# Embedding tower: gathered rows, normalised projections, pairwise products, three-layer head

A Trainium2 kernel in raw Bass, and a series of changes to it. Each change is traced through the code, then its result is given.

The kernel takes 512 samples as four blocks of four units, 32 samples to a unit. GpSimd gathers embedding rows into 128-row slots of `g_sb`; TensorE transposes them, forms norm products in `psG`, mixes the scaled rows in `psU`, projects them into the two `psB` banks and takes pairwise products into `psZ`. The scalar and vector engines evacuate each bank, compute square sums, roots and reciprocals, and build `T` and `Zs`; DMA relays then move `Zs` into `Zt` for the linear layer and the hidden layers. The last two blocks run partly in a separate tail with their own banks and counters. All order between engines and DMA queues comes from hand-placed semaphores, many of them counted per unit, half, quarter or block.

## The inputs

The reference program's inputs, by name, type and shape:

~~~text
r_dense_t: float32 [512, 256]
ids: int32 [512, 26]
tbl_0: float32 [1250, 64]
tbl_1: float32 [12500, 64]
tbl_2: float32 [125000, 64]
tbl_3: float32 [12500, 64]
tbl_4: float32 [1250, 64]
tbl_5: float32 [1000, 64]
tbl_6: float32 [12500, 64]
tbl_7: float32 [1250, 64]
tbl_8: float32 [12500, 64]
tbl_9: float32 [125000, 64]
tbl_10: float32 [1000, 64]
tbl_11: float32 [1000, 64]
tbl_12: float32 [1250, 64]
tbl_13: float32 [12500, 64]
tbl_14: float32 [12500, 64]
tbl_15: float32 [12500, 64]
tbl_16: float32 [12500, 64]
tbl_17: float32 [1000, 64]
tbl_18: float32 [1000, 64]
tbl_19: float32 [1250, 64]
tbl_20: float32 [1000, 64]
tbl_21: float32 [125000, 64]
tbl_22: float32 [1000, 64]
tbl_23: float32 [1250, 64]
tbl_24: float32 [1000, 64]
tbl_25: float32 [1000, 64]
W_top1: float32 [768, 512]
b_top1: float32 [512]
W_top2: float32 [512, 256]
b_top2: float32 [256]
W_top3: float32 [256, 1]
L0_rec_Wd: float32 [128, 256]
L0_rec_gd: float32 [128]
L0_rec_bd: float32 [128]
L0_rec_Ws: float32 [128, 64]
L0_rec_gs: float32 [128]
L0_rec_bs: float32 [128]
L0_rec_Wsi: float32 [32, 26]
L0_rec_gsi: float32 [32]
L0_rec_bsi: float32 [32]
L0_rec_Wl: float32 [512, 528]
L0_rec_gl: float32 [512]
L0_rec_bl: float32 [512]
~~~

## The kernel

This version passes the check below. Parts that the changes do not touch are left out, as marked.

~~~python
from contextlib import ExitStack
import concourse.bass as bass
from concourse import mybir
F32 = mybir.dt.float32
I32 = mybir.dt.int32
ALU = mybir.AluOpType
ACT = mybir.ActivationFunctionType
AX = mybir.AxisListType.X
P = 128
BATCH, NSP, DSP = 512, 26, 64
E, PROJ = 128, 32
FLIN, FOUT = 512, 384
DENSE, H1, H2 = 256, 512, 256
EPS = 1e-5
BLOCKS, BU, HS, US = 4, 4, 64, 16
UNITS = BLOCKS * BU
BS = 2 * HS
SLOTS = HS * NSP // P
ALL_SLOTS = BLOCKS * SLOTS
NEW = ((0, 4), (4, 7), (7, 10), (10, 13))
SPAN = 6
KD, KZ, K1, K2 = DENSE // P, FOUT // P, H1 // P, H2 // P
COLS = PROJ + 1
CW = 5
FIRST = [max(1, CW * q) for q in range(7)]
ROWS = [PROJ + 1 - i for i in FIRST]
BASE = [0] + [PROJ + 2 + sum(ROWS[1:q]) for q in range(1, 7)]
KL = BASE[6] + ROWS[6]
EXTRA = PROJ
LAST = BLOCKS - 1
LINEAR = BU + 2
PS = BS // 2
EARLY, ALL = (9, 9, 10), FLIN // P * CW
FIRST_IDS = 2 * NEW[0][1]
NA = PROJ + 2
GQ = 8
WIDTHS = (KD * E, E, P, SLOTS * PROJ, SLOTS * SPAN, 1, PROJ, CW * PROJ, CW, 1, CW, 1, CW, 1,
          K1 + 2 * K2 + 2 * KZ)
SMALL = [sum(WIDTHS[:n]) for n in range(len(WIDTHS) + 1)]
def first_sample(c):
    return P * c // NSP
def pieces(j):
    out = []
    for c in range(SLOTS):
        lo = max(US * j, first_sample(c))
        hi = min(US * j + US - 1, (P * c + P - 1) // NSP)
        if lo <= hi:
            out.append((c, lo, hi + 1))
    return out
def tower(nc, table, ids, small, rows, bs_rows, dense, wl, w1, w2, out):
    with ExitStack() as ctx:
        def sb(name, shape, dt=F32):
            return ctx.enter_context(nc.sbuf_tensor(name, shape, dt))
        def ps(name):
            return ctx.enter_context(nc.psum_tensor(name, [P, 512], F32))
        def sem(name):
            return ctx.enter_context(nc.semaphore(name))
# ... lines 58 to 88 left out
        B = sb("B", [P, 2, US * PROJ])
# ... lines 90 to 101 left out
        w1_g = sb("w1_g", [P, KZ, H1])
        b1_z = sb("b1_z", [P, K1])
        w2_sb = sb("w2_sb", [P, K1, H2])
        xstat = sb("xstat", [P, 4, 6])
        xmv = sb("xmv", [P, 4, 2])
        xsd = sb("xsd", [P, 4])
        xr = sb("xr", [P, 4])
        xn = sb("xn", [P, 4, E])
        xT = sb("xT", [P, BATCH])
        g_sb = sb("g_sb", [P, ALL_SLOTS, P])
        sT = sb("sT", [P, 2, 4 * P])
        prod = sb("prod", [P, 4 * P])
        qA = sb("qA", [P, 8])
        sdA = sb("sdA", [P, 8])
        rA = sb("rA", [P, 8])
        U = sb("U", [P, 2, US * PROJ])
        sqB = sb("sqB", [P, 2, US * PROJ])
        ssB = sb("ssB", [P, 2, US])
        sdB = sb("sdB", [P, 2, US])
        rB = sb("rB", [P, 2, US])
        T = sb("T", [P, 2, 2, US, 2 + PROJ])
        Zs = sb("Zs", [PROJ, 2, 2, 7 * CW, PS])
        Zt = sb("Zt", [P, BLOCKS, 2, CW, PS])
        zT = sb("zT", [P, KZ * BS])
        z_sq = sb("z_sq", [P, FLIN // P * BS])
        zsd = sb("zsd", [P, BS])
        zr = sb("zr", [P, BS])
        hd = sb("hd", [P, K1, BATCH])
        h1 = sb("h1", [P, K1 * BS])
        h1T = sb("h1T", [P, K1 * BS])
        h2T = sb("h2T", [P, K2 * BS])
        h1T_last = sb("h1T_last", [P, K1 * BS])
        h2T_last = sb("h2T_last", [P, K2 * BS])
        y_sb = sb("y_sb", [1, BATCH])
        psT, psG, psU, psZ, psW, psH = ps("psT"), ps("psG"), ps("psU"), ps("psZ"), ps("psW"), ps("psH")
        psB = [ps("psB0"), ps("psB1")]
        psX = psB[0]
        psD = [psW, psH, psW, psH]
        psL, psV, psF, psO, psY = [psZ, psZ, psT, psU], psG, [psH, psB[0], psB[1]], [psU, psT], psG
        psS = [psH, psH, psG]
        psW_third = [psW, psH]
        d_ids, d_more, d_small, d_rows, d_bs, d_dense, d_wl, d_w1d, d_w1, d_w2, d_out = (
            sem(n) for n in ("d_ids", "d_more", "d_small", "d_rows", "d_bs", "d_dense", "d_wl", "d_w1d", "d_w1",
                             "d_w2", "d_out"))
        gathered = [sem(f"gathered{n}") for n in range(ALL_SLOTS)]
        ids_added, more_added = sem("ids_added"), sem("more_added")
        eps_ready, fills = sem("eps_ready"), sem("fills")
        w_prep = sem("w_prep")
        wsT_done, wsT_ready, gram_done, gram_ready = (sem(n) for n in ("wsT_done", "wsT_ready", "gram_done",
                                                                      "gram_ready"))
        wsi_ready, wsum_done, wsum_ready = sem("wsi_ready"), sem("wsum_done"), sem("wsum_ready")
        bias_done, bias_kept, B_added = sem("bias_done"), sem("bias_kept"), sem("B_added")
        x_mul, x_stat, x_sd, x_tr, x_col, xT_ready, x1_done, x1_ready = (
            sem(n) for n in ("x_mul", "x_stat", "x_sd", "x_tr", "x_col", "xT_ready", "x1_done", "x1_ready"))
        am_ready, wl_scaled, m_done, m_kept = sem("am_ready"), sem("wl_scaled"), sem("m_done"), sem("m_kept")
        bz_done, bz_ready, w1_ready = sem("bz_done"), sem("bz_ready"), sem("w1_ready")
        wl_summed, m_prep, m_shift = sem("wl_summed"), sem("m_prep"), sem("m_shift")
        hd_biased = sem("hd_biased")
        hd_done, hd_ready = sem("hd_done"), sem("hd_ready")
        tr_done, sT_ready, G_done, A_mul, A_sum, A_q, A_sd, A_r, s_scaled = (
            sem(n) for n in ("tr_done", "sT_ready", "G_done", "A_mul", "A_sum", "A_q", "A_sd", "A_r", "s_scaled"))
        U_done, U_ready = sem("U_done"), sem("U_ready")
        B_done, B_squared, B_summed, B_sd, B_recip, T_ready = (
            sem(n) for n in ("B_done", "B_squared", "B_summed", "B_sd", "B_recip", "T_ready"))
        x_in, Z_done, Z_kept = sem("x_in"), sem("Z_done"), sem("Z_kept")
        d_zt = [sem(f"d_zt{b}") for b in range(BLOCKS)]
        d_zt_act, d_zt_pool = sem("d_zt_act"), sem("d_zt_pool")
        W_done, zT_ready, W_squared, W_summed, W_sd, W_recip = (
            sem(n) for n in ("W_done", "zT_ready", "W_squared", "W_summed", "W_sd", "W_recip"))
        h1_done, h1_scaled, h1_added, h1_ready, h2_done, h2_ready, y_done, y_copied = (
            sem(n) for n in ("h1_done", "h1_scaled", "h1_added", "h1_ready", "h2_done", "h2_ready", "y_done",
                             "y_copied"))
        W_f, zT_f, sq_f, hd_scaled, h1_f, h1a_f, h1T_f, h2_f = (
            sem(n) for n in ("W_f", "zT_f", "sq_f", "hd_scaled", "h1_f", "h1a_f", "h1T_f", "h2_f"))
        h2T_f = [sem(f"h2T_f{f}") for f in range(K2)]
        def z_places(u, gq):
            b, lo = u // BU, 2 * US * (u % 2) + GQ * gq
            bank = psZ if u < UNITS - 1 else psU
            return (Zs[:, b % 2, u % BU // 2, 0:COLS, lo:lo + GQ],
                    bank[gq * PROJ:(gq + 1) * PROJ, 0:GQ * COLS].rearrange("p (c s) -> p c s", s=GQ))
        def relay(queue, b, q, lo, hi, landed):
            queue.dma_start(Zt[BASE[q]:BASE[q] + ROWS[q], b, lo:hi, :, :],
                            Zs[FIRST[q] - 1:PROJ, b % 2, lo:hi, CW * q:CW * (q + 1), :]).then_inc(landed, 16)
        block = ctx.enter_context(nc.Block())
        @block.sync
        def _(sp):
            sp.dma_start(ids_sb[:, 0:2 * FIRST_IDS], ids[:, 0:2 * FIRST_IDS]).then_inc(d_ids, 16)
            sp.dma_start(small_sb[:, :], small).then_inc(d_small, 16)
            sp.dma_start(ids_sb[:, 2 * FIRST_IDS:], ids[:, 2 * FIRST_IDS:]).then_inc(d_more, 16)
            sp.dma_start(w1_sb[:, KZ:, :], w1[:, KZ:, :]).then_inc(d_w1d, 16)
            sp.wait_ge(gathered[3], 32)
            sp.dma_start(wl_sb[:, :, :], wl).then_inc(d_wl, 16)
            sp.wait_ge(gathered[7], 32)
            sp.dma_start(w1_sb[:, 0:KZ, :], w1[:, 0:KZ, :]).then_inc(d_w1, 16)
            sp.wait_ge(gathered[11], 32)
            sp.dma_start(w2_sb[:, :, :], w2).then_inc(d_w2, 16)
            for b in range(BLOCKS - 1):
                sp.wait_ge(Z_kept, 4 * BU * (b + 1))
                if b == 0:
                    sp.wait_ge(fills, 5)
                for q in range(7):
                    relay(sp, b, q, 0, 2, d_zt[b])
            sp.wait_ge(Z_kept, 4 * (UNITS - 2))
            for q in range(7):
                relay(sp, LAST, q, 0, 1, d_zt[LAST])
            sp.wait_ge(Z_kept, 4 * UNITS)
            for q in (0, 3, 5):
                relay(sp, LAST, q, 1, 2, d_zt[LAST])
            sp.wait_ge(y_copied, BLOCKS)
            sp.dma_start(out.rearrange("b o -> o b"), y_sb[:, :]).then_inc(d_out, 16)
            sp.wait_ge(d_out, 16)
        @block.gpsimd
        def _(pool):
            pool.wait_ge(d_ids, 16)
            pool.tensor_tensor(row_id[:, 0:FIRST_IDS], first_ids[:, 0, :], first_ids[:, 1, :],
                               ALU.add).then_inc(ids_added, 1)
            pool.wait_ge(ids_added, 1)
            for k in range(ALL_SLOTS):
                if 2 * k == FIRST_IDS:
                    pool.wait_ge(more_added, 1)
                for h in range(2):
                    pool.indirect_dma_start(
                        g_sb[:, k, h * DSP:(h + 1) * DSP], None, table,
                        bass.IndirectOffsetOnAxis(row_id[:, 2 * k + h:2 * k + h + 1], 0),
                    ).then_inc(gathered[k], 16)
            pool.wait_ge(Z_kept, 4 * UNITS)
            for q in (2, 6):
                relay(pool, LAST, q, 1, 2, d_zt_pool)
        @block.tensor
        def _(pe):
            def transposes(u):
                b, (lo, hi) = u // BU, NEW[u % BU]
                if u:
                    pe.wait_ge(sT_ready, u)
                for n, c in enumerate(range(lo, hi)):
                    pe.wait_ge(gathered[SLOTS * b + c], 32)
                    mm = pe.transpose(psT[:, n * P:(n + 1) * P], g_sb[:, SLOTS * b + c, :], eye_sb)
                mm.then_inc(tr_done, 1)
            def norms(u):
                lo, hi = NEW[u % BU]
                pe.wait_ge(sT_ready, u + 1)
                if u == 0:
                    pe.wait_ge(gram_ready, 2)
                else:
                    pe.wait_ge(A_mul, u)
                for n in range(hi - lo):
                    mm = pe.matmul(psG[:, n * P:(n + 1) * P], sT[:, u % 2, n * P:(n + 1) * P], gram[:, :],
                                   start=True, stop=True)
                mm.then_inc(G_done, 1)
            def mix(u):
                b, j = u // BU, u % BU
                pe.wait_ge(s_scaled, u + 1)
                if u == 0:
                    pe.wait_ge(wsi_ready, 1)
                    pe.wait_ge(bias_kept, 1)
                else:
                    pe.wait_ge(U_ready, u)
                ps_ = pieces(j)
                for n, (c, lo, hi) in enumerate(ps_):
                    s0 = first_sample(c)
                    mm = pe.matmul(psU[:, (lo - US * j) * PROJ:(hi - US * j) * PROJ], g_sb[:, SLOTS * b + c, :],
                                   wsi_x[:, c, lo - s0:hi - s0, :], start=(n == 0), stop=(n == len(ps_) - 1),
                                   skip_group_check=True)
                mm.then_inc(U_done, 1)
            def project(u):
# ... lines 267 to 277 left out
                for h in range(2):
                    pe.matmul(psB[h][:, :], ws_g[h * DSP:(h + 1) * DSP, :], U[h * DSP:(h + 1) * DSP, u % 2, :],
                              start=not (last and h == 0), stop=True).then_inc(B_done, 1)
            def inner(u):
                pe.wait_ge(x_in, u + 1)
# ... lines 283 to 287 left out
                for quarters in ((0, 1, 2, 3),) if u < UNITS - 1 else ((0, 1), (2, 3)):
                    pe.wait_ge(T_ready, 2 * u + 1 + quarters[-1] // 2)
                    for n in range(GQ):
                        for gq in quarters:
# ... lines 292 to 314 left out
            def variance(b):
                pe.wait_ge(W_squared, b + 1 if b < LAST - 1 else BLOCKS)
                if b == 0:
                    pe.wait_ge(bz_ready, 1)
                elif b < LAST - 1:
                    pe.wait_ge(y_copied, b)
# ... lines 321 to 339 left out
            def third_layer1():
                pe.wait_ge(zT_ready, BLOCKS)
                pe.wait_ge(T_ready, 2 * UNITS)
                for f in range(K1):
                    mm = top1(LAST - 1, f, psB[f // 2][:, f % 2 * BS:(f % 2 + 1) * BS])
                    if f % 2:
                        mm.then_inc(h1_done, 1)
            def third_layer2(k_lo, k_hi):
                for k in range(k_lo, k_hi):
                    pe.wait_ge(h1_ready, LAST + k // 2)
                    for f in range(K2):
                        mm = pe.matmul(psW[:, f * BS:(f + 1) * BS], w2_sb[:, k, f * P:(f + 1) * P],
                                       h1T[:, k * BS:(k + 1) * BS], start=(k == 0 and f == 0),
                                       stop=(k == K1 - 1), skip_group_check=True)
                if k_hi == K1:
                    mm.then_inc(h2_done, 1)
# ... lines 356 to 364 left out
            def output(b):
                pe.wait_ge(h2_ready, b + 1)
                pe.wait_ge(h1_scaled, b + 1)
                for k in range(K2):
                    mm = pe.matmul(psH[0:1, FOUT:FOUT + BS], w3_c[:, k:k + 1], h2T[:, k * BS:(k + 1) * BS],
                                   start=(k == 0), stop=(k == K2 - 1))
                mm.then_inc(y_done, 1)
            def last_linear(f):
                at = f % 2 * BS if f < 2 else 0
                for jj in range(CW):
                    mm = pe.matmul(psL[f][:, at:at + BS], wl_g[0:KL, jj, f * P:(f + 1) * P],
                                   Zt[0:KL, LAST, :, jj, :], start=(jj == 0), stop=(jj == CW - 1))
                mm.then_inc(W_f, 1)
            def last_block():
                pe.wait_ge(d_zt[LAST], 10 * 16)
                pe.wait_ge(d_zt_act, 2 * 16)
                pe.wait_ge(d_zt_pool, 2 * 16)
                pe.wait_ge(Z_kept, 4 * UNITS)
                pe.wait_ge(sT_ready, UNITS)
                last_linear(0)
                third_layer2(2, K1)
                last_linear(1)
                last_linear(2)
                last_linear(3)
                pe.wait_ge(zT_f, KZ)
                top1(LAST, 0, psF[0][:, 0:BS])
                pe.wait_ge(W_sd, LAST)
                for f in range(FLIN // P):
                    pe.wait_ge(sq_f, f + 1)
                    mm = pe.matmul(psV[:, 0:BS], ones_sb[:, :], z_sq[:, f * BS:(f + 1) * BS], start=(f == 0),
                                   stop=(f == FLIN // P - 1))
                mm.then_inc(W_summed, 1)
                top1(LAST, 1, psF[0][:, BS:2 * BS]).then_inc(h1_f, 1)
                pe.wait_ge(h1_scaled, BLOCKS)
                top1(LAST, 2, psF[1][:, 0:BS]).then_inc(h1_f, 1)
                top1(LAST, 3, psF[2][:, 0:BS]).then_inc(h1_f, 1)
                pe.wait_ge(W_sd, BLOCKS)
                for f in range(K2):
                    pe.matmul(psO[f][:, 0:BS], bs_sb[0:1, E + f * P:E + (f + 1) * P], zsd[0:1, :], start=True,
                              stop=False)
                for k in range(K1):
                    pe.wait_ge(h1T_f, max(k, 1))
                    for f in range(K2):
                        mm = pe.matmul(psO[f][:, 0:BS], w2_sb[:, k, f * P:(f + 1) * P],
                                       h1T_last[:, k * BS:(k + 1) * BS], start=False, stop=(k == K1 - 1))
                        if k == K1 - 1:
                            mm.then_inc(h2_f, 1)
                pe.wait_ge(h2_ready, LAST)
                for k in range(K2):
                    mm = pe.matmul(psZ[0:1, 0:BS], w3_c[:, k:k + 1], h2T[:, k * BS:(k + 1) * BS],
                                   start=(k == 0), stop=(k == K2 - 1))
                mm.then_inc(y_done, 1)
                for k in range(K2):
                    pe.wait_ge(h2T_f[k], 1)
                    mm = pe.matmul(psY[0:1, 0:BS], w3_c[:, k:k + 1], h2T_last[:, k * BS:(k + 1) * BS],
                                   start=(k == 0), stop=(k == K2 - 1))
                mm.then_inc(y_done, 1)
# ... lines 422 to 453 left out
            def x_sum():
                pe.wait_ge(xT_ready, 1)
                pe.wait_ge(hd_ready, 4)
                pe.matmul(psH[EXTRA:EXTRA + 2, :], ones2[:, :], xT[:, :], start=True, stop=True).then_inc(x1_done, 1)
            pe.wait_ge(d_small, 16)
            pe.wait_ge(w_prep, 2)
# ... lines 460 to 466 left out
            pe.wait_ge(wsT_ready, 1)
            pe.matmul(psG[:, 0:P], wsT[:, :], wsT[:, :], start=True, stop=True).then_inc(gram_done, 1)
            pe.wait_ge(w_prep, 5)
            pe.matmul(psU[0:1, 0:PROJ], sel_sb, wsi_c[:, 0, :], start=True, stop=True).then_inc(wsum_done, 1)
# ... lines 471 to 479 left out
            def step(t):
                b, j = (t - LINEAR) // BU, (t - LINEAR) % BU
                late = 0 <= b < LAST
                mix(t)
                if t + 1 < UNITS:
                    transposes(t + 1)
                project(t)
                if t + 1 < UNITS:
                    norms(t + 1)
                if late and j == 1 and t < UNITS - 1:
                    linear(b, EARLY[b], ALL)
                if t:
                    inner(t - 1)
                if t == UNITS - 1:
                    linear(b, EARLY[b], ALL)
                if t == 0:
                    dense_part(3)
                if t == 1:
                    x_sum()
                    shift_part(0, 2)
                if t == 2:
                    shift_part(2, CW)
                if t == 3:
                    bias_part()
                if late and j == 0:
                    if b:
                        output(b - 1)
                    linear(b, 0, EARLY[b])
                if late and j == 1 and t < UNITS - 1:
                    variance(b)
                if late and j == 2:
                    layer1(b)
                if late and j == 3:
                    layer2(b)
# ... lines 514 to 521 left out
        def _(act):
            def rows_out(u):
                lo, hi = NEW[u % BU]
                act.wait_ge(tr_done, u + 1)
                if u >= 2:
                    act.wait_ge(G_done, u - 1)
                act.activation(sT[:, u % 2, 0:(hi - lo) * P], psT[:, 0:(hi - lo) * P], ACT.Copy).then_inc(sT_ready, 1)
# ... lines 529 to 534 left out
            def keep_u(u):
                act.wait_ge(U_done, u + 1)
                if u >= 2:
                    act.wait_ge(B_done, 2 * (u - 1))
                act.activation(U[:, u % 2, :], psU[:, :], ACT.Copy).then_inc(U_ready, 1)
            def squares_b(u, h):
                if u == UNITS - 1 and h == 0:
                    act.wait_ge(B_done, 2 * u + 1)
                    at = psB[0][:, :]
                else:
                    act.wait_ge(B_added, min(2 * u + h + 1, 2 * UNITS - 1))
                    at = B[:, h, :]
                if u:
                    act.wait_ge(B_summed, 2 * (u - 1) + h + 1)
                act.activation(sqB[:, h, :], at, ACT.Square).then_inc(B_squared, 1)
            def deviation_b(u, h):
                act.wait_ge(B_summed, 2 * u + h + 1)
                if u:
                    act.wait_ge(B_recip, 2 * (u - 1) + h + 1)
                act.activation(sdB[:, h, :], ssB[:, h, :], ACT.Sqrt, bias=eps_c[:, :],
                               scale=1.0 / PROJ).then_inc(B_sd, 1)
# ... lines 556 to 564 left out
            def keep_z(u, gq):
                b, j = u // BU, u % BU
                act.wait_ge(Z_done, 4 * u + gq + 1)
                if j == 0 and gq == 0:
                    if b == 0:
                        act.wait_ge(fills, 5)
                    if b >= 2:
                        act.wait_ge(d_zt[b - 2], 7 * 16)
                to, product = z_places(u, gq)
                act.activation(to, product, ACT.Copy).then_inc(Z_kept, 1)
            def squares_w(b):
                act.wait_ge(W_done, b + 1)
                if b:
                    act.wait_ge(W_summed, b)
                act.activation(z_sq[:, :], psW[:, :], ACT.Square).then_inc(W_squared, 1)
            def third_squares(g):
                if g == 0:
                    act.wait_ge(zT_ready, LAST)
                    act.wait_ge(W_summed, LAST - 1)
                act.wait_ge(W_done, LAST + g)
                act.activation(z_sq[:, 2 * g * BS:2 * (g + 1) * BS], psW_third[g][:, 0:2 * BS],
                               ACT.Square).then_inc(W_squared, 1)
            def deviation_w(b):
                act.wait_ge(W_summed, b + 1)
                if b:
                    act.wait_ge(W_recip, b)
                bank = psS[b] if b < LAST else psV
                act.activation(zsd[:, :], bank[:, 0:BS], ACT.Sqrt, bias=eps_c[:, :], scale=1.0 / FLIN).then_inc(W_sd, 1)
            def relu1(b):
                act.wait_ge(h1_added, b + 1)
                if b:
                    act.wait_ge(h2_done, b)
                act.activation(h1T[:, :], h1[:, :], ACT.Relu).then_inc(h1_ready, 1)
            def relu2(b):
                act.wait_ge(h2_done, b + 1)
                if b:
                    act.wait_ge(y_done, b)
                for f in range(K2):
                    last = act.activation(h2T[:, f * BS:(f + 1) * BS], psW[:, f * BS:(f + 1) * BS], ACT.Relu,
                                          bias=b2_c[:, f:f + 1])
                last.then_inc(h2_ready, 1)
            act.wait_ge(d_ids, 16)
            act.dma_start(dense_sb[:, :, :], dense).then_inc(d_dense, 16)
            act.dma_start(rows_sb[:, :], rows.broadcast_to([P, rows.shape[1]])).then_inc(d_rows, 16)
            act.dma_start(bs_sb[:, :], bs_rows).then_inc(d_bs, 16)
            act.wait_ge(eps_ready, 1)
# ... lines 611 to 617 left out
            def keep_hd(f):
                act.wait_ge(hd_done, f + 1)
                act.activation(hd[:, f, :], psD[f][:, :], ACT.Copy).then_inc(hd_ready, 1)
            def prepare(t):
                if t == 1:
                    act.wait_ge(d_wl, 16)
                for jj in {1: (0, 1), 2: (2, 3), 3: (4,)}.get(t, ()):
                    act.activation(wl_g[:, jj, :], wl_sb[:, jj, :], ACT.Identity,
                                   accum_out=wl_sum[:, jj:jj + 1]).then_inc(wl_summed, 1)
                if t == 4:
                    act.wait_ge(w_prep, 7)
                for jj in {4: (0, 1), 5: (2, 3), 6: (4,)}.get(t, ()):
                    act.activation(wl_g[:, jj, :], wl_sb[:, jj, :], ACT.Identity, bias=wl_off[:, jj:jj + 1],
                                   scale=gg[:, jj:jj + 1]).then_inc(wl_scaled, 1)
                if t == 6:
                    act.wait_ge(m_shift, 1)
                    act.wait_ge(wl_scaled, CW)
                    act.activation(wl_g[0:NA, 0, :], psW[0:NA, :], ACT.Identity, bias=m_off[0:NA, :],
                                   scale=g_i[0:NA, :]).then_inc(m_kept, 1)
                if t == 7:
                    act.wait_ge(hd_ready, K1)
                    act.wait_ge(bz_ready, 1)
                for f in {7: (0, 1), 8: (2, 3)}.get(t, ()):
                    act.activation(hd[:, f, :], hd[:, f, :], ACT.Identity, bias=b1_z[:, f:f + 1]).then_inc(hd_biased, 1)
            keep_hd(0)
            keep_hd(1)
            rows_out(0)
            act.wait_ge(x_tr, 1)
            act.activation(xT[:, :], psB[0][:, :], ACT.Copy).then_inc(xT_ready, 1)
            deviation_a(0)
            keep_hd(2)
            def step(t):
                b, j = (t - LINEAR) // BU, (t - LINEAR) % BU
                late = 0 <= b < LAST
                if late and j == 0 and b:
                    relu2(b - 1)
                if late and j == 2:
                    deviation_w(b)
                keep_u(t)
                if t + 1 < UNITS:
                    rows_out(t + 1)
                else:
                    third_squares(0)
                prepare(t)
                if late and j == 3:
                    relu1(b)
                squares_b(t, 0)
                squares_b(t, 1)
                enter_x(t)
                if t + 1 < UNITS:
                    deviation_a(t + 1)
                if late and j == 1 and t < UNITS - 1:
                    squares_w(b)
                if 0 < t < UNITS - 1:
                    keep_z(t - 1, 0)
                deviation_b(t, 0)
                if t == UNITS - 1:
                    keep_z(t - 1, 0)
                    deviation_b(t, 1)
                    third_squares(1)
                    keep_z(t - 1, 1)
                    keep_z(t - 1, 2)
                elif t:
                    keep_z(t - 1, 1)
                    keep_z(t - 1, 2)
                    deviation_b(t, 1)
                    keep_z(t - 1, 3)
                else:
                    deviation_b(t, 1)
                if t == 0:
                    keep_hd(3)
                if t == 1:
                    act.wait_ge(x1_done, 1)
                    act.wait_ge(fills, 5)
                    act.activation(Zt[EXTRA:EXTRA + 2, :, :, 0, :],
                                   psH[EXTRA:EXTRA + 2, :].rearrange("p (b h s) -> p b h s", b=BLOCKS, h=2),
                                   ACT.Identity, bias=one_row[EXTRA:EXTRA + 2, :]).then_inc(x1_ready, 1)
            for t in range(UNITS):
                step(t)
            keep_z(UNITS - 1, 0)
            keep_z(UNITS - 1, 1)
            act.wait_ge(Z_kept, 4 * UNITS)
            for q in (1, 4):
                relay(act, LAST, q, 1, 2, d_zt_act)
            deviation_w(LAST - 1)
            for g in range(2):
                act.wait_ge(h1_added, LAST + g)
                act.wait_ge(h2_done, LAST - 1)
                act.activation(h1T[:, 2 * g * BS:2 * (g + 1) * BS], h1[:, 2 * g * BS:2 * (g + 1) * BS],
                               ACT.Relu).then_inc(h1_ready, 1)
            act.wait_ge(W_summed, LAST)
            act.wait_ge(zT_f, 2)
            act.activation(z_sq[:, 0:2 * BS], psZ[:, 0:2 * BS], ACT.Square).then_inc(sq_f, 2)
            act.wait_ge(zT_f, 3)
            act.activation(z_sq[:, 2 * BS:3 * BS], psT[:, 0:BS], ACT.Square).then_inc(sq_f, 1)
            relu2(LAST - 1)
            act.wait_ge(W_f, 4)
            act.activation(z_sq[:, 3 * BS:4 * BS], psU[:, 0:BS], ACT.Square).then_inc(sq_f, 1)
            deviation_w(LAST)
            for n, (lo, hi) in enumerate(((0, 2), (2, 3), (3, 4))):
                act.wait_ge(h1a_f, n + 1)
                act.activation(h1T_last[:, lo * BS:hi * BS], h1[:, lo * BS:hi * BS], ACT.Relu).then_inc(h1T_f, 1)
            act.wait_ge(h2_f, 1)
            act.activation(h2T_last[:, 0:BS], psO[0][:, 0:BS], ACT.Relu).then_inc(h2T_f[0], 1)
        @block.vector
        def _(dve):
            def mult_a(u):
                b, (lo, hi) = u // BU, NEW[u % BU]
                n = hi - lo
                dve.wait_ge(G_done, u + 1)
                dve.tensor_tensor(prod[:, 0:n * P], psG[:, 0:n * P],
                                  g_sb[:, SLOTS * b + lo:SLOTS * b + hi, :].rearrange("p k d -> p (k d)"),
                                  ALU.mult).then_inc(A_mul, 1)
            def sums_a(u):
                n = NEW[u % BU][1] - NEW[u % BU][0]
                dve.wait_ge(A_mul, u + 1)
                dve.tensor_reduce(qA[:, 0:2 * n], prod[:, 0:n * P].rearrange("p (m d) -> p m d", d=DSP), AX,
                                  ALU.add).then_inc(A_sum, 1)
                dve.wait_ge(A_sum, u + 1)
                dve.tensor_scalar(qA[:, 0:2 * n], qA[:, 0:2 * n], 0.0, None, ALU.max).then_inc(A_q, 1)
            def recip_a(u):
                n = NEW[u % BU][1] - NEW[u % BU][0]
                dve.wait_ge(A_sd, u + 1)
                dve.reciprocal(rA[:, 0:2 * n], sdA[:, 0:2 * n]).then_inc(A_r, 1)
            def scale_a(u):
                b, (lo, hi) = u // BU, NEW[u % BU]
# ... lines 744 to 748 left out
            def add_b(u, h):
                dve.wait_ge(B_done, 2 * u + h + 1)
                if u:
                    dve.wait_ge(T_ready, 2 * (u - 1) + h + 1)
                dve.tensor_tensor(B[:, h, :].rearrange("p (s j) -> p s j", j=PROJ),
                                  psB[h][:, :].rearrange("p (s j) -> p s j", j=PROJ),
                                  bias[:, :].rearrange("p (o j) -> p o j", o=1).broadcast_to([P, US, PROJ]),
                                  ALU.add).then_inc(B_added, 1)
            def sums_b(u, h):
                dve.wait_ge(B_squared, 2 * u + h + 1)
                dve.tensor_reduce(ssB[:, h, :], sqB[:, h, :].rearrange("p (s j) -> p s j", j=PROJ), AX,
                                  ALU.add).then_inc(B_summed, 1)
            def recip_b(u, h):
                dve.wait_ge(B_sd, 2 * u + h + 1)
                dve.reciprocal(rB[:, h, :], sdB[:, h, :]).then_inc(B_recip, 1)
            def norm_b(u, h):
                dve.wait_ge(B_recip, 2 * u + h + 1)
                if u >= 2:
                    dve.wait_ge(Z_done, 4 * (u - 1))
                at = psB[0][:, :] if u == UNITS - 1 and h == 0 else B[:, h, :]
                dve.tensor_tensor(T[:, u % 2, h, :, 2:], at.rearrange("p (s j) -> p s j", j=PROJ),
                                  rB[:, h, :].rearrange("p (s o) -> p s o", o=1).broadcast_to([P, US, PROJ]),
                                  ALU.mult).then_inc(T_ready, 1)
            def keep_zT(b):
                dve.wait_ge(W_squared, b + 1)
                if b:
                    dve.wait_ge(h1_done, b)
                dve.tensor_copy(zT[:, :], psW[:, 0:FOUT]).then_inc(zT_ready, 1)
            def recip_w(b):
                dve.wait_ge(W_sd, b + 1)
                if b:
                    dve.wait_ge(h1_scaled, b)
                dve.reciprocal(zr[:, :], zsd[:, :]).then_inc(W_recip, 1)
            def scale_h1(b):
                dve.wait_ge(W_recip, b + 1)
# ... lines 784 to 790 left out
            def add_hd(b):
                dve.wait_ge(h1_scaled, b + 1)
                if b == 0:
                    dve.wait_ge(hd_biased, K1)
                h = h1[:, :].rearrange("p (f s) -> p f s", f=K1)
                dve.tensor_tensor(h, h, hd[:, :, b * BS:(b + 1) * BS], ALU.add).then_inc(h1_added, 1)
            def third_zT(g):
                if g == 0:
                    dve.wait_ge(W_done, LAST)
                    dve.wait_ge(h1_done, LAST - 1)
                    dve.tensor_copy(zT[:, 0:2 * BS], psW_third[0][:, 0:2 * BS]).then_inc(zT_ready, 1)
                else:
                    dve.wait_ge(W_squared, BLOCKS)
                    dve.tensor_copy(zT[:, 2 * BS:3 * BS], psW_third[1][:, 0:BS]).then_inc(zT_ready, 1)
            def third_scale_h1():
                dve.wait_ge(W_recip, LAST)
                dve.wait_ge(h1_ready, LAST - 1)
                for g in range(2):
                    h = h1[:, 2 * g * BS:2 * (g + 1) * BS].rearrange("p (f s) -> p f s", f=2)
                    dve.wait_ge(h1_done, LAST + g)
                    dve.tensor_tensor(h, psB[g][:, 0:2 * BS].rearrange("p (f s) -> p f s", f=2),
                                      zr[:, :].rearrange("p (o s) -> p o s", o=1).broadcast_to([P, 2, BS]),
                                      ALU.mult).then_inc(h1_scaled, 1)
                    dve.wait_ge(h1_scaled, LAST + g)
                    dve.tensor_tensor(h, h, hd[:, 2 * g:2 * (g + 1), (LAST - 1) * BS:LAST * BS],
                                      ALU.add).then_inc(h1_added, 1)
            def last_block():
                dve.wait_ge(W_f, 2)
                dve.tensor_copy(zT[:, 0:2 * BS], psZ[:, 0:2 * BS]).then_inc(zT_f, 2)
                dve.wait_ge(W_f, 3)
                dve.tensor_copy(zT[:, 2 * BS:3 * BS], psT[:, 0:BS]).then_inc(zT_f, 1)
                dve.wait_ge(W_sd, BLOCKS)
                for g in range(2):
                    h = hd[:, 2 * g:2 * (g + 1), LAST * BS:]
                    dve.tensor_tensor(h, h, zsd[:, :].rearrange("p (o s) -> p o s", o=1).broadcast_to([P, 2, BS]),
                                      ALU.mult).then_inc(hd_scaled, 1)
                dve.wait_ge(h1_ready, BLOCKS)
                for n, (lo, hi) in enumerate(((0, 2), (2, 3), (3, 4))):
                    dve.wait_ge(hd_scaled, 1 if n == 0 else 2)
                    dve.wait_ge(h1_f, n + 1)
                    dve.tensor_tensor(h1[:, lo * BS:hi * BS].rearrange("p (f s) -> p f s", f=hi - lo),
                                      psF[n][:, 0:(hi - lo) * BS].rearrange("p (f s) -> p f s", f=hi - lo),
                                      hd[:, lo:hi, LAST * BS:], ALU.add).then_inc(h1a_f, 1)
                dve.reciprocal(part[:, :], zsd[0:1, :]).then_inc(W_recip, 1)
                dve.wait_ge(h2_f, 2)
                dve.tensor_scalar(h2T_last[:, BS:2 * BS], psO[1][:, 0:BS], 0.0, None, ALU.max).then_inc(h2T_f[1], 1)
                dve.wait_ge(y_done, LAST)
                dve.tensor_copy(y_sb[:, (LAST - 1) * BS:LAST * BS], psZ[0:1, 0:BS]).then_inc(y_copied, 1)
                dve.wait_ge(W_recip, BLOCKS)
                dve.wait_ge(y_done, BLOCKS)
                dve.tensor_tensor(y_sb[:, LAST * BS:], psY[0:1, 0:BS], part[:, :], ALU.mult).then_inc(y_copied, 1)
            def copy_y(b):
                dve.wait_ge(y_done, b + 1)
                dve.tensor_copy(y_sb[:, b * BS:(b + 1) * BS],
                                psH[0:1, FOUT:FOUT + BS]).then_inc(y_copied, 1)
            dve.memset(eps_c[:, :], EPS).then_inc(eps_ready, 1)
            dve.memset(ones2[:, 0:1], 1.0).then_inc(fills, 1)
# ... lines 848 to 854 left out
            dve.tensor_tensor(row_id[:, FIRST_IDS:], more_ids[:, 0, :], more_ids[:, 1, :],
                              ALU.add).then_inc(more_added, 1)
            dve.wait_ge(d_small, 16)
            dve.tensor_reduce(ws_mean[:, :], ws_sb, AX, ALU.add).then_inc(w_prep, 1)
            dve.wait_ge(w_prep, 1)
            dve.scalar_tensor_tensor(out=ws_c[:, :], in0=ws_mean[:, :].broadcast_to([P, E]), scalar=-1.0 / E,
                                     in1=ws_sb, op0=ALU.mult, op1=ALU.add).then_inc(w_prep, 1)
            wsi = wsi_f.rearrange("p (c j) -> p c j", c=SLOTS)
            dve.tensor_reduce(wsi_sum[:, :], wsi, AX, ALU.add).then_inc(w_prep, 1)
            dve.wait_ge(d_rows, 16)
            dve.wait_ge(w_prep, 3)
# ... lines 866 to 883 left out
            for h in range(2):
                hs = slice(h * DSP, (h + 1) * DSP)
                dve.tensor_copy(gram[hs, hs], psG[hs, hs]).then_inc(gram_ready, 1)
            dve.wait_ge(x_stat, 1)
            for s in range(4):
# ... lines 889 to 893 left out
            dve.wait_ge(x_sd, 1)
            dve.reciprocal(xr[:, :], xsd[:, :]).then_inc(x_stat, 1)
            dve.wait_ge(x_stat, 3)
            for s in range(4):
# ... lines 898 to 901 left out
            dve.tensor_tensor(xn[:, :, :], xn[:, :, :],
                              gd_b.rearrange("p (o e) -> p o e", o=1).broadcast_to([P, 4, E]), ALU.mult).then_inc(x_stat, 1)
            dve.wait_ge(x_stat, 5)
            dve.tensor_tensor(xn[:, :, :], xn[:, :, :],
                              bd_b.rearrange("p (o e) -> p o e", o=1).broadcast_to([P, 4, E]), ALU.add).then_inc(x_col, 1)
            dve.wait_ge(bias_done, 1)
            dve.tensor_copy(bias[:, :], psU[:, 0:PROJ]).then_inc(bias_kept, 1)
# ... lines 909 to 918 left out
            for jj in range(CW):
                last = dve.scalar_tensor_tensor(out=am[:, jj, 0:PROJ], in0=one_i, scalar=b_j[:, jj:jj + 1],
                                                in1=dj[:, jj, :], op0=ALU.mult, op1=ALU.add)
            last.then_inc(am_ready, 1)
            def step(t):
                b, j = (t - LINEAR) // BU, (t - LINEAR) % BU
                late = 0 <= b < LAST
                if late and j == 2:
                    recip_w(b)
                if late and j == 3:
                    scale_h1(b)
                    add_hd(b)
                if t == UNITS - 1:
                    third_zT(0)
                if t == 3:
                    dve.wait_ge(m_done, 1)
                    dve.bn_stats(mstat[0:NA, :], psW[0:NA, :]).then_inc(m_prep, 1)
                    dve.wait_ge(m_prep, 1)
                    dve.bn_aggr(mmv[0:NA, :], mstat[0:NA, :]).then_inc(m_prep, 1)
                    dve.wait_ge(m_prep, 2)
                    dve.tensor_scalar(m_off[0:NA, :], mmv[0:NA, 0:1], -1.0, g_i[0:NA, :], ALU.mult,
                                      ALU.mult).then_inc(m_shift, 1)
                if t == 4:
                    dve.wait_ge(bz_done, 1)
                    dve.tensor_tensor(b1_z[:, :], psH[:, 0:K1], b1_c, ALU.add).then_inc(bz_ready, 1)
                if t < UNITS - 1:
                    add_b(t, 0)
                add_b(t, 1)
                if t + 1 < UNITS:
                    mult_a(t + 1)
                    sums_a(t + 1)
                if late and j == 0 and b:
                    copy_y(b - 1)
                sums_b(t, 0)
# ... lines 953 to 981 left out
def kernel(**inputs):
# ... lines 983 to 987 left out
    def chunks(a):
        a = a.reshape(BLOCKS, BU, 2, US, NSP).transpose(0, 2, 1, 3, 4).reshape(BLOCKS, 2, SLOTS, P)
        return np.ascontiguousarray(a.transpose(3, 0, 2, 1).reshape(P, 2 * ALL_SLOTS))
    def on_partitions(a):
        return np.ascontiguousarray(a.reshape(-1, P, a.shape[1]).transpose(1, 0, 2))
    def full(a):
        return np.concatenate([a, np.zeros((P - a.shape[0], a.shape[1]), a.dtype)])
# ... lines 995 to 1043 left out
    args = [nc.dram_tensor(f"in_{n}", a.shape, mybir.dt.from_np(a.dtype), kind="ExternalInput").ap()
            for n, a in arrays.items()]
    out = nc.dram_tensor("out_y", (BATCH, 1), F32, kind="ExternalOutput").ap()
# ... lines 1047 to 1050 left out
~~~

## The check

Each version is built for the chip and then run in the instruction-level simulator with its race detector on. The run must end, and the outputs must be finite and agree with the reference within bounds. A version can fail by a data race (a PSUM bank conflict among them), a semaphore race, a deadlock, NaN or inf, wrong values, a read of memory that it has not written, or a refusal by the build. The simulator fills memory that was never written with NaN and refuses most reads of bytes that still belong to an earlier tile.

## Change 1, to the kernel above

~~~diff
--- before.py
+++ after.py
@@ -113,12 +113,11 @@
         prod = sb("prod", [P, 4 * P])
         qA = sb("qA", [P, 8])
         sdA = sb("sdA", [P, 8])
-        rA = sb("rA", [P, 8])
         U = sb("U", [P, 2, US * PROJ])
         sqB = sb("sqB", [P, 2, US * PROJ])
         ssB = sb("ssB", [P, 2, US])
         sdB = sb("sdB", [P, 2, US])
-        rB = sb("rB", [P, 2, US])
+        rB_last = sb("rB_last", [P, US])
         T = sb("T", [P, 2, 2, US, 2 + PROJ])
         Zs = sb("Zs", [PROJ, 2, 2, 7 * CW, PS])
         Zt = sb("Zt", [P, BLOCKS, 2, CW, PS])
@@ -136,6 +135,8 @@
         psT, psG, psU, psZ, psW, psH = ps("psT"), ps("psG"), ps("psU"), ps("psZ"), ps("psW"), ps("psH")
         psB = [ps("psB0"), ps("psB1")]
         psX = psB[0]
+        rB = psZ[:, 3 * P:3 * P + 2 * US].rearrange("p (h s) -> p h s", h=2)
+        rA = psZ[:, 3 * P + 2 * US:3 * P + 2 * US + 8]
         psD = [psW, psH, psW, psH]
         psL, psV, psF, psO, psY = [psZ, psZ, psT, psU], psG, [psH, psB[0], psB[1]], [psU, psT], psG
         psS = [psH, psH, psG]
@@ -760,14 +761,15 @@
                                   ALU.add).then_inc(B_summed, 1)
             def recip_b(u, h):
                 dve.wait_ge(B_sd, 2 * u + h + 1)
-                dve.reciprocal(rB[:, h, :], sdB[:, h, :]).then_inc(B_recip, 1)
+                r = rB_last[:, :] if u == UNITS - 1 and h == 0 else rB[:, h, :]
+                dve.reciprocal(r, sdB[:, h, :]).then_inc(B_recip, 1)
             def norm_b(u, h):
                 dve.wait_ge(B_recip, 2 * u + h + 1)
                 if u >= 2:
                     dve.wait_ge(Z_done, 4 * (u - 1))
-                at = psB[0][:, :] if u == UNITS - 1 and h == 0 else B[:, h, :]
+                at, r = (psB[0][:, :], rB_last[:, :]) if u == UNITS - 1 and h == 0 else (B[:, h, :], rB[:, h, :])
                 dve.tensor_tensor(T[:, u % 2, h, :, 2:], at.rearrange("p (s j) -> p s j", j=PROJ),
-                                  rB[:, h, :].rearrange("p (s o) -> p s o", o=1).broadcast_to([P, US, PROJ]),
+                                  r.rearrange("p (s o) -> p s o", o=1).broadcast_to([P, US, PROJ]),
                                   ALU.mult).then_inc(T_ready, 1)
             def keep_zT(b):
                 dve.wait_ge(W_squared, b + 1)
~~~

The change drops the SBUF tensors `rA` and `rB`, makes both views of `psZ` from column `3 * P` on, and gives the last unit's first half a new SBUF tensor `rB_last`. Two things are to be checked: whether every Vector access to `rA` and `rB` is ordered against the `inner` matmuls that write `psZ`, and whether no `tensor_tensor` takes two PSUM inputs.

`recip_a(u)` writes `rA[:, 0:2 * n]`, now columns from 416 on of `psZ`, on 128 partitions, behind one wait: `dve.wait_ge(A_sd, u + 1)`. `z_places` puts the products of every unit but the last in columns 0 to 263 of the same 2 KiB bank, one 32-partition quadrant per quarter. On the tensor queue `step(1)` issues `norms(2)` and then `inner(0)`. `recip_a(2)` needs `norms(2)`, through `mult_a(2)` and `sums_a(2)`, but no count of `Z_done`: the scalar `step(1)` places `deviation_a(t + 1)` ahead of `keep_z(t - 1, 0)`, and `norm_b` waits on `Z_done` only for `u >= 2`. The reciprocal can therefore write while `inner(0)` writes. The Trainium skill's page on PSUM states that two engines in one bank and quadrant collide even at disjoint columns.

At the second place `norm_b` pairs `psB[0]` with `rB_last` in SBUF, or `B` in SBUF with `rB` in PSUM. One PSUM input each, so `norm_b` holds; the unordered writes to `psZ` remain.

Verdict: it fails with a data race.

Result: the version failed with a data race.

~~~text
PsumBankConflict: PSUM bank conflict (core 0): DVE WRITE(psZ) and the earlier PE WRITE(psZ) both use PSUM bank 3, partitions 0-31, and nothing orders them: the earlier instruction is PE instruction #85 and engine DVE is only synchronized with PE instructions through #56. Two engines may not access one 2048-byte PSUM bank within the same 32-partition quadrant at the same time, reads included and whether or not their bytes overlap (here partitions 0-31 on PE and 0-127 on DVE): the bank is one single-ported RAM per partition and the hardware does not arbitrate. On trn2 the NEFF runs to completion and NRT reports TRAINIUM_NC_ERROR_TYPE_PSUM_COLLISION (NRT_EXEC_COMPLETED_WITH_ERR, code 1004), a colliding read can return corrupted data and a colliding Activation or DVE write is mostly dropped; measured for every pairing of a PE write, an Activation read or write and a DVE read or write in one block, clean across quadrants and across banks. Order the two with a semaphore wait, or put them on different banks. (neuron-cc's scheduler fences such pairs, in a pass concourse does not run; Tile serializes the accesses to each PSUM bank.)
[cut]
~~~

## Change 2, to the kernel above

~~~diff
--- before.py
+++ after.py
@@ -376,13 +376,13 @@
                                    Zt[0:KL, LAST, :, jj, :], start=(jj == 0), stop=(jj == CW - 1))
                 mm.then_inc(W_f, 1)
             def last_block():
+                third_layer2(2, K1)
                 pe.wait_ge(d_zt[LAST], 10 * 16)
-                pe.wait_ge(d_zt_act, 2 * 16)
-                pe.wait_ge(d_zt_pool, 2 * 16)
+                pe.wait_ge(d_zt_act, 16)
+                pe.wait_ge(d_zt_pool, 3 * 16)
                 pe.wait_ge(Z_kept, 4 * UNITS)
                 pe.wait_ge(sT_ready, UNITS)
                 last_linear(0)
-                third_layer2(2, K1)
                 last_linear(1)
                 last_linear(2)
                 last_linear(3)
~~~

The change moves `third_layer2(2, K1)` to the head of the tensor engine's `last_block` and sets its waits to 16 on `d_zt_act` and 48 on `d_zt_pool`. Two things are to be checked: whether nothing that `third_layer2` waits for depends on work queued after it, and whether the two waits match the relays that the scalar and gpsimd queues issue on `d_zt_act` and `d_zt_pool`.

`third_layer2(2, K1)` waits for `h1_ready` at `LAST + k // 2`, which is 4. `relu1(0)` and `relu1(1)` give 2, and `for g in range(2)` in the scalar tail gives two more, after `h1_added` 3 and 4. Those rest on `h1_done` from `third_layer1`, which `last_block` does not call. The only matmuls now behind the moved call that stood before it are `last_linear(0)`, one `W_f` increment; the printed `W_f` waits ask for 2, 3 and 4. This place holds.

The scalar queue issues two relays on `d_zt_act`, `q` 1 and 4, 16 each. `pe.wait_ge(d_zt_act, 16)` can be met by either one or by parts of both: the Trainium skill's DMA page says that transfers in flight on one semaphore fill each other's counts. `last_linear(0)` reads `Zt[0:KL, ...]`, 127 rows that include both relays' rows, so some may be stale.

gpsimd issues only two relays, 32, against `pe.wait_ge(d_zt_pool, 3 * 16)`, which can never pass. That wait is queued after the ambiguous one, which is therefore met first.

Verdict: it fails with a semaphore race.

Result: the version failed with a semaphore race.

~~~text
SemaphoreRace: PE (I-1582) waits for semaphore $223 d_zt_act >= 16, which can be met by Activation (I-2210) (incremented it to 16) and also by Activation (I-2211) (incremented it to 32): on hardware the wait may pass after either.
~~~

## Change 3, to the kernel above

~~~diff
--- before.py
+++ after.py
@@ -113,12 +113,11 @@
         prod = sb("prod", [P, 4 * P])
         qA = sb("qA", [P, 8])
         sdA = sb("sdA", [P, 8])
-        rA = sb("rA", [P, 8])
         U = sb("U", [P, 2, US * PROJ])
         sqB = sb("sqB", [P, 2, US * PROJ])
         ssB = sb("ssB", [P, 2, US])
         sdB = sb("sdB", [P, 2, US])
-        rB = sb("rB", [P, 2, US])
+        rB_last = sb("rB_last", [P, US])
         T = sb("T", [P, 2, 2, US, 2 + PROJ])
         Zs = sb("Zs", [PROJ, 2, 2, 7 * CW, PS])
         Zt = sb("Zt", [P, BLOCKS, 2, CW, PS])
@@ -136,6 +135,7 @@
         psT, psG, psU, psZ, psW, psH = ps("psT"), ps("psG"), ps("psU"), ps("psZ"), ps("psW"), ps("psH")
         psB = [ps("psB0"), ps("psB1")]
         psX = psB[0]
+        rA, rB = psG[:, 0:8], psG[:, 8:8 + 2 * US].rearrange("p (h s) -> p h s", h=2)
         psD = [psW, psH, psW, psH]
         psL, psV, psF, psO, psY = [psZ, psZ, psT, psU], psG, [psH, psB[0], psB[1]], [psU, psT], psG
         psS = [psH, psH, psG]
@@ -244,6 +244,8 @@
                     pe.wait_ge(gram_ready, 2)
                 else:
                     pe.wait_ge(A_mul, u)
+                if u >= 2:
+                    pe.wait_ge(T_ready, 2 * (u - 1))
                 for n in range(hi - lo):
                     mm = pe.matmul(psG[:, n * P:(n + 1) * P], sT[:, u % 2, n * P:(n + 1) * P], gram[:, :],
                                    start=True, stop=True)
@@ -765,9 +767,9 @@
                 dve.wait_ge(B_recip, 2 * u + h + 1)
                 if u >= 2:
                     dve.wait_ge(Z_done, 4 * (u - 1))
-                at = psB[0][:, :] if u == UNITS - 1 and h == 0 else B[:, h, :]
+                at, r = (psB[0][:, :], rB_last[:, :]) if u == UNITS - 1 and h == 0 else (B[:, h, :], rB[:, h, :])
                 dve.tensor_tensor(T[:, u % 2, h, :, 2:], at.rearrange("p (s j) -> p s j", j=PROJ),
-                                  rB[:, h, :].rearrange("p (s o) -> p s o", o=1).broadcast_to([P, US, PROJ]),
+                                  r.rearrange("p (s o) -> p s o", o=1).broadcast_to([P, US, PROJ]),
                                   ALU.mult).then_inc(T_ready, 1)
             def keep_zT(b):
                 dve.wait_ge(W_squared, b + 1)
~~~

The change makes `rA` and `rB` views of `psG`, adds a `T_ready` wait to `norms`, and lets `norm_b` read a new SBUF tensor `rB_last` for the last unit's first half. Two things are to be checked: whether `rB_last` holds that half's reciprocals when `norm_b` reads it, and whether every read of `rA` and `rB` ends before `norms` overwrites `psG`.

`recip_b(u, h)` still ends in `dve.reciprocal(rB[:, h, :], sdB[:, h, :])` for every unit, so for unit 15, half 0 the 16 reciprocals go to columns 8 to 23 of `psG` and `B_recip` reaches 31. `norm_b(15, 0)` waits for exactly that 31 and passes. It then picks `(psB[0][:, :], rB_last[:, :])`. The diff names `rB_last` twice, in its declaration `sb("rB_last", [P, US])` and in this read; no line of the diff writes it. All 128 by 16 elements are unwritten memory when the multiply reads them, and the semaphore count vouches for a different buffer.

For the second place, `mix(u - 1)` waits for `s_scaled` at `u` before `norms(u)` on the tensor queue, which ends the reads of `rA`. The wait for `T_ready` at `2 * (u - 1)` ends both reads of `rB` by `norm_b(u - 2)`, and `rB` of unit `u - 1` is filled only after `mult_a(u)`. That place holds. The last unit's first half of `T` is still computed from memory nobody filled.

Verdict: it reads memory that it has not written, or goes out of bounds.

Result: the version read memory that it had not written, or went out of bounds.

~~~text
RuntimeError: Attempt to read data for sbuf tensor rB_last (id: 57) accessed memory that's uninitialized
~~~

## Change 4, to the kernel above

This one passes the check and is taken as given; later changes start from it.

~~~diff
--- before.py
+++ after.py
@@ -113,12 +113,11 @@
         prod = sb("prod", [P, 4 * P])
         qA = sb("qA", [P, 8])
         sdA = sb("sdA", [P, 8])
-        rA = sb("rA", [P, 8])
         U = sb("U", [P, 2, US * PROJ])
         sqB = sb("sqB", [P, 2, US * PROJ])
         ssB = sb("ssB", [P, 2, US])
         sdB = sb("sdB", [P, 2, US])
-        rB = sb("rB", [P, 2, US])
+        rB_last = sb("rB_last", [P, US])
         T = sb("T", [P, 2, 2, US, 2 + PROJ])
         Zs = sb("Zs", [PROJ, 2, 2, 7 * CW, PS])
         Zt = sb("Zt", [P, BLOCKS, 2, CW, PS])
@@ -136,6 +135,7 @@
         psT, psG, psU, psZ, psW, psH = ps("psT"), ps("psG"), ps("psU"), ps("psZ"), ps("psW"), ps("psH")
         psB = [ps("psB0"), ps("psB1")]
         psX = psB[0]
+        rA, rB = psG[:, 0:8], psG[:, 8:8 + 2 * US].rearrange("p (h s) -> p h s", h=2)
         psD = [psW, psH, psW, psH]
         psL, psV, psF, psO, psY = [psZ, psZ, psT, psU], psG, [psH, psB[0], psB[1]], [psU, psT], psG
         psS = [psH, psH, psG]
@@ -244,6 +244,8 @@
                     pe.wait_ge(gram_ready, 2)
                 else:
                     pe.wait_ge(A_mul, u)
+                if u >= 2:
+                    pe.wait_ge(T_ready, 2 * (u - 1))
                 for n in range(hi - lo):
                     mm = pe.matmul(psG[:, n * P:(n + 1) * P], sT[:, u % 2, n * P:(n + 1) * P], gram[:, :],
                                    start=True, stop=True)
@@ -760,14 +762,15 @@
                                   ALU.add).then_inc(B_summed, 1)
             def recip_b(u, h):
                 dve.wait_ge(B_sd, 2 * u + h + 1)
-                dve.reciprocal(rB[:, h, :], sdB[:, h, :]).then_inc(B_recip, 1)
+                r = rB_last[:, :] if u == UNITS - 1 and h == 0 else rB[:, h, :]
+                dve.reciprocal(r, sdB[:, h, :]).then_inc(B_recip, 1)
             def norm_b(u, h):
                 dve.wait_ge(B_recip, 2 * u + h + 1)
                 if u >= 2:
                     dve.wait_ge(Z_done, 4 * (u - 1))
-                at = psB[0][:, :] if u == UNITS - 1 and h == 0 else B[:, h, :]
+                at, r = (psB[0][:, :], rB_last[:, :]) if u == UNITS - 1 and h == 0 else (B[:, h, :], rB[:, h, :])
                 dve.tensor_tensor(T[:, u % 2, h, :, 2:], at.rearrange("p (s j) -> p s j", j=PROJ),
-                                  rB[:, h, :].rearrange("p (s o) -> p s o", o=1).broadcast_to([P, US, PROJ]),
+                                  r.rearrange("p (s o) -> p s o", o=1).broadcast_to([P, US, PROJ]),
                                   ALU.mult).then_inc(T_ready, 1)
             def keep_zT(b):
                 dve.wait_ge(W_squared, b + 1)
~~~

## Change 5, on top of change 4

~~~diff
--- before.py
+++ after.py
@@ -244,8 +244,6 @@
                     pe.wait_ge(gram_ready, 2)
                 else:
                     pe.wait_ge(A_mul, u)
-                if u >= 2:
-                    pe.wait_ge(T_ready, 2 * (u - 1))
                 for n in range(hi - lo):
                     mm = pe.matmul(psG[:, n * P:(n + 1) * P], sT[:, u % 2, n * P:(n + 1) * P], gram[:, :],
                                    start=True, stop=True)
~~~

The change removes from `norms` the wait on `T_ready` that applied from the third unit on, leaving `rA` and `rB` in `psG`. Two things are to be checked: whether some remaining wait orders the reads of `rB` by `norm_b(u - 2)` before `norms(u)` writes `psG`, and whether the reads of `rA` by `scale_a(u - 1)` are likewise finished by then.

`rB[:, 1, :]` is columns 24 to 39 of `psG`, and `norms(2)` writes columns 0 to 383 there. `norm_b(0, 1)` reads those columns and increments only `T_ready`. `norms(2)` keeps waits for `sT_ready` 3 and `A_mul` 2. `A_mul` reaches 2 with `mult_a(1)`, which the vector `step(0)` places before `sums_b(0, 0)`, so before unit 0's `rB` is filled. `rows_out(2)` gives `sT_ready` 3 after `tr_done` and `G_done`; the scalar wait on `B_recip` in `deviation_b(1, 0)` is queued later. `mix(1)` waits for `s_scaled` 2 and `U_ready` 1, which do not count `norm_b`; the place of `scale_a(1)` in the vector `step` and most of `project` are left out. The tensor queue's wait for unit 0's `T_ready` sits in `inner(0)`, issued after `norms(2)` in `step(1)`. The matmul can thus write the bank while `norm_b(0, 1)` reads it.

For `rA`, `mix(1)` needs `s_scaled` at 2, the count of `scale_a(1)`, and precedes `norms(2)` on the queue, so that place holds. The read of `rB` stays exposed: it shares the bank with the matmul, and its very columns are overwritten.

Verdict: it fails with a data race.

Result: the version failed with a data race.

~~~text
PsumBankConflict: PSUM bank conflict (core 0): PE WRITE(psG) and the earlier DVE READ(psG) both use PSUM bank 1, partitions 0-31, and nothing orders them: the earlier instruction is DVE instruction #72 and engine PE is only synchronized with DVE instructions through #68. Two engines may not access one 2048-byte PSUM bank within the same 32-partition quadrant at the same time, reads included and whether or not their bytes overlap (here partitions 0-127 on DVE and 0-127 on PE): the bank is one single-ported RAM per partition and the hardware does not arbitrate. On trn2 the NEFF runs to completion and NRT reports TRAINIUM_NC_ERROR_TYPE_PSUM_COLLISION (NRT_EXEC_COMPLETED_WITH_ERR, code 1004), a colliding read can return corrupted data and a colliding Activation or DVE write is mostly dropped; measured for every pairing of a PE write, an Activation read or write and a DVE read or write in one block, clean across quadrants and across banks. Order the two with a semaphore wait, or put them on different banks. (neuron-cc's scheduler fences such pairs, in a pass concourse does not run; Tile serializes the accesses to each PSUM bank.)
[cut]
~~~

## Change 6, on top of change 4

~~~diff
--- before.py
+++ after.py
@@ -37,6 +37,8 @@
 WIDTHS = (KD * E, E, P, SLOTS * PROJ, SLOTS * SPAN, 1, PROJ, CW * PROJ, CW, 1, CW, 1, CW, 1,
           K1 + 2 * K2 + 2 * KZ)
 SMALL = [sum(WIDTHS[:n]) for n in range(len(WIDTHS) + 1)]
+def behind(u):
+    return u % BU == 0
 def first_sample(c):
     return P * c // NSP
 def pieces(j):
@@ -171,6 +173,7 @@
         h1_done, h1_scaled, h1_added, h1_ready, h2_done, h2_ready, y_done, y_copied = (
             sem(n) for n in ("h1_done", "h1_scaled", "h1_added", "h1_ready", "h2_done", "h2_ready", "y_done",
                              "y_copied"))
+        sq_added = sem("sq_added")
         W_f, zT_f, sq_f, hd_scaled, h1_f, h1a_f, h1T_f, h2_f = (
             sem(n) for n in ("W_f", "zT_f", "sq_f", "hd_scaled", "h1_f", "h1a_f", "h1T_f", "h2_f"))
         h2T_f = [sem(f"h2T_f{f}") for f in range(K2)]
@@ -225,7 +228,7 @@
                         bass.IndirectOffsetOnAxis(row_id[:, 2 * k + h:2 * k + h + 1], 0),
                     ).then_inc(gathered[k], 16)
             pool.wait_ge(Z_kept, 4 * UNITS)
-            for q in (2, 6):
+            for q in (2, 4, 6):
                 relay(pool, LAST, q, 1, 2, d_zt_pool)
         @block.tensor
         def _(pe):
@@ -378,13 +381,13 @@
                                    Zt[0:KL, LAST, :, jj, :], start=(jj == 0), stop=(jj == CW - 1))
                 mm.then_inc(W_f, 1)
             def last_block():
+                third_layer2(2, K1)
                 pe.wait_ge(d_zt[LAST], 10 * 16)
-                pe.wait_ge(d_zt_act, 2 * 16)
-                pe.wait_ge(d_zt_pool, 2 * 16)
+                pe.wait_ge(d_zt_act, 16)
+                pe.wait_ge(d_zt_pool, 3 * 16)
                 pe.wait_ge(Z_kept, 4 * UNITS)
                 pe.wait_ge(sT_ready, UNITS)
                 last_linear(0)
-                third_layer2(2, K1)
                 last_linear(1)
                 last_linear(2)
                 last_linear(3)
@@ -656,11 +659,14 @@
                 if late and j == 2:
                     deviation_w(b)
                 keep_u(t)
-                if t + 1 < UNITS:
+                if t + 1 < UNITS and behind(t + 1):
+                    prepare(t)
                     rows_out(t + 1)
+                elif t + 1 < UNITS:
+                    rows_out(t + 1)
+                    prepare(t)
                 else:
                     third_squares(0)
-                prepare(t)
                 if late and j == 3:
                     relu1(b)
                 squares_b(t, 0)
@@ -698,10 +704,9 @@
                 step(t)
             keep_z(UNITS - 1, 0)
             keep_z(UNITS - 1, 1)
+            deviation_w(LAST - 1)
             act.wait_ge(Z_kept, 4 * UNITS)
-            for q in (1, 4):
-                relay(act, LAST, q, 1, 2, d_zt_act)
-            deviation_w(LAST - 1)
+            relay(act, LAST, 1, 1, 2, d_zt_act)
             for g in range(2):
                 act.wait_ge(h1_added, LAST + g)
                 act.wait_ge(h2_done, LAST - 1)
@@ -712,9 +717,9 @@
             act.activation(z_sq[:, 0:2 * BS], psZ[:, 0:2 * BS], ACT.Square).then_inc(sq_f, 2)
             act.wait_ge(zT_f, 3)
             act.activation(z_sq[:, 2 * BS:3 * BS], psT[:, 0:BS], ACT.Square).then_inc(sq_f, 1)
-            relu2(LAST - 1)
             act.wait_ge(W_f, 4)
             act.activation(z_sq[:, 3 * BS:4 * BS], psU[:, 0:BS], ACT.Square).then_inc(sq_f, 1)
+            relu2(LAST - 1)
             deviation_w(LAST)
             for n, (lo, hi) in enumerate(((0, 2), (2, 3), (3, 4))):
                 act.wait_ge(h1a_f, n + 1)
@@ -822,6 +827,12 @@
                 dve.tensor_copy(zT[:, 0:2 * BS], psZ[:, 0:2 * BS]).then_inc(zT_f, 2)
                 dve.wait_ge(W_f, 3)
                 dve.tensor_copy(zT[:, 2 * BS:3 * BS], psT[:, 0:BS]).then_inc(zT_f, 1)
+                for n, f in enumerate((1, 2, 3)):
+                    dve.wait_ge(sq_f, 1 + f)
+                    if n:
+                        dve.wait_ge(sq_added, n)
+                    dve.tensor_tensor(z_sq[:, 0:BS], z_sq[:, 0:BS], z_sq[:, f * BS:(f + 1) * BS],
+                                      ALU.add).then_inc(sq_added, 1)
                 dve.wait_ge(W_sd, BLOCKS)
                 for g in range(2):
                     h = hd[:, 2 * g:2 * (g + 1), LAST * BS:]
@@ -933,7 +944,7 @@
                     add_hd(b)
                 if t == UNITS - 1:
                     third_zT(0)
-                if t == 3:
+                if t == 4:
                     dve.wait_ge(m_done, 1)
                     dve.bn_stats(mstat[0:NA, :], psW[0:NA, :]).then_inc(m_prep, 1)
                     dve.wait_ge(m_prep, 1)
@@ -941,9 +952,9 @@
                     dve.wait_ge(m_prep, 2)
                     dve.tensor_scalar(m_off[0:NA, :], mmv[0:NA, 0:1], -1.0, g_i[0:NA, :], ALU.mult,
                                       ALU.mult).then_inc(m_shift, 1)
-                if t == 4:
+                if t == 6:
                     dve.wait_ge(bz_done, 1)
-                    dve.tensor_tensor(b1_z[:, :], psH[:, 0:K1], b1_c, ALU.add).then_inc(bz_ready, 1)
+                    dve.tensor_tensor(b1_z[:, :], psH[:, 0:K1 * P:P], b1_c, ALU.add).then_inc(bz_ready, 1)
                 if t < UNITS - 1:
                     add_b(t, 0)
                 add_b(t, 1)
~~~

The change reorders scalar-engine work, moves one relay to gpsimd and `third_layer2` forward, sums the `z_sq` chunks on the vector engine, and moves and strides the `psH` read for `b1_z`. Two things are to be checked: whether `psH[:, 0:K1 * P:P]` names the columns that `bias_part` fills, and whether the in-place sums in `z_sq[:, 0:BS]` agree, in order and value, with `last_block`'s `psV` matmuls.

With `K1` 4 and `P` 128, `psH[:, 0:K1 * P:P]` names columns 0, 128, 256 and 384. The version it starts from reads `psH[:, 0:K1]`, columns 0 to 3, and the diff changes nothing in `bias_part`. Three of the four biases therefore come from the wrong columns. That is a fault of values, which shows only when the finished outputs are compared.

The scalar engine squares two chunks at once with `.then_inc(sq_f, 2)`. The first vector sum waits for `sq_f` at 2 and rewrites `z_sq[:, 0:BS]`. In the tensor engine's `last_block`, the `psV` matmul for `f = 0` waits for `sq_f` at 1 and reads the same `z_sq[:, 0:BS]`. Its earlier `pe.wait_ge(zT_f, KZ)` covers the vector copies into `zT` queued just before the sums, not the sums, and the printed tensor waits do not name `sq_added`. One increment releases both, so the read races with the write. The loop also still adds all four chunks, so a sum that lands first is counted again. This conflict arises during the run, ahead of the comparison.

Verdict: it fails with a data race.

Result: the version failed with a data race.

~~~text
RaceCondition: Single-core race (core 0)
READ(z_sq) without proper synchronization with prior op WRITE(z_sq) which is DVE instruction #292, but this READ is only synchronized with DVE instructions through #291.
Prior Instruction I-2868 : DVE TensorTensor wait:S[sq_f]>=2 out=[dt.float32@z_sq_set:[[512, 128], [1, 128]]] in=[dt.float32@z_sq_set:[[512, 128], [1, 128]], dt.float32@z_sq_set+128:[[512, 128], [1, 128]]] op=AluOpType.add  update:S[sq_added]++1
Current Instruction I-1625 :  PE Matmult wait:S[sq_f]>=1 out=[dt.float32@psG_set:[[512, 128], [1, 128]]] in=[dt.float32@z_sq_set:[[512, 128], [1, 128]], dt.float32@ones_sb_set:[[128, 128], [1, 128]]] start_tensor_calc=True stop_tensor_calc=False tile_size=(128, 128) tile_position=(0, 0) 
~~~
